# A change to a kernel

A Trainium2 kernel in raw Bass. Each change is traced through the code before it is run; then its result is given, and at the end why.

## The inputs

From the reference program:

~~~python
kernel_name = 'mk_adaln_ffn_d1_seqx_r8_fa1f01'
~~~

The reference program's inputs, by name, type and shape:

~~~text
x: float32 [128, 32, 512]
cond_128: float32 [128, 128]
L0_cond_W0: float32 [128, 128]
L0_cond_b0: float32 [128]
L0_cond_W1: float32 [128, 128]
L0_cond_b1: float32 [128]
L0_cond_W2: float32 [128, 8]
L0_cond_b2: float32 [8]
L0_cond_weight: float32 [8, 32, 32, 1]
L0_cond_bias_k: float32 [8, 32]
L0_ffn_W_base: float32 [512, 512]
L0_ffn_gate_W: float32 [8, 512]
L0_ffn_A: float32 [8, 8, 512]
L0_ffn_B: float32 [8, 512, 8]
~~~

## The kernel

This version passes the check below.

~~~python
import concourse.bass as bass
from concourse import mybir
from contextlib import ExitStack
def adaln_moe_ffn_kernel(nc, x, cond, w0, b0, w1, b1, w2, b2, mix_w, mix_b, w_base, gate_w, lora_a, lora_b, out):
    f32, f32r = mybir.dt.float32, mybir.dt.float32r
    ALU = mybir.AluOpType
    ACT = mybir.ActivationFunctionType
    AX = mybir.AxisListType
    P = 128
    BATCH, CH, D = x.shape
    K = mix_w.shape[0]
    E, R, _ = lora_a.shape
    ER = E * R
    GA = ER + E
    SPT = P // CH
    TILES = BATCH // SPT
    C = D // P
    SLOTS = 4
    GROUPS = TILES // SLOTS
    QUAD = 32
    PARTS = P // QUAD
    HALF = D // 2
    WIDE = D + GA
    LOW = -3.0e38
    OPB = P // CH
    BLOCKS = CH // OPB
    x_tiles = x.rearrange("(t s) c d -> t (s c) d", s=SPT)
    out_tiles = out.rearrange("(t s) c d -> t (s c) d", s=SPT)
    ctx = ExitStack()
    with ctx:
        def sb(name, shape, dt=f32):
            return ctx.enter_context(nc.sbuf_tensor(name, shape, dt))
        def sem(name):
            return ctx.enter_context(nc.semaphore(name))
        ident = sb("ident", [P, P])
        ones = sb("ones", [P, P])
        ones_r = sb("ones_r", [P, P], f32r)
        cond_sb = sb("cond_sb", [P, P])
        condT = sb("condT", [P, P])
        w0_sb = sb("w0_sb", [P, P])
        w1_sb = sb("w1_sb", [P, P])
        w2_sb = sb("w2_sb", [P, K])
        b0_col = sb("b0_col", [P, 1])
        b1_col = sb("b1_col", [P, 1])
        b2_row = sb("b2_row", [1, K])
        h1T = sb("h1T", [P, P])
        h2T = sb("h2T", [P, P])
        att_max = sb("att_max", [P, 1])
        att_neg = sb("att_neg", [P, 1])
        att_exp = sb("att_exp", [P, K])
        att_sum = sb("att_sum", [P, 1])
        att_inv = sb("att_inv", [P, 1])
        att = sb("att", [P, K])
        att_parts = sb("att_parts", [P, PARTS, QUAD])
        attT = sb("attT", [P, BATCH], f32r)
        mix_raw = sb("mix_raw", [P, CH + 1, CH])
        mix_parts = sb("mix_parts", [P, CH + 1, CH], f32r)
        agg_nat = sb("agg_nat", [P, CH + 1, CH])
        warm = sb("warm", [P, 1])
        agg_bd = sb("agg_bd", [P, TILES, SPT, CH])
        agg_b = sb("agg_b", [P, TILES])
        w_nat = sb("w_nat", [P, C, D])
        wT_hi = sb("wT_hi", [P, C, WIDE], f32r)
        wT_lo = sb("wT_lo", [P, C, WIDE], f32r)
        ga_nat = sb("ga_nat", [GA, D])
        b_nat = sb("b_nat", [P, C, ER])
        b_twice = sb("b_twice", [P, C, 2, ER])
        bT_hi = sb("bT_hi", [P, D], f32r)
        bT_lo = sb("bT_lo", [P, D], f32r)
        w_sum = sb("w_sum", [P, D])
        ga_sum = sb("ga_sum", [P, GA])
        x_sb = sb("x_sb", [P, SLOTS, D])
        xb = sb("xb", [P, SLOTS, D])
        xb_part = sb("xb_part", [P, 2, D])
        y_hi = sb("y_hi", [P, 2, C, P], f32r)
        y_lo = sb("y_lo", [P, 2, C, P], f32r)
        ga = sb("ga", [P, GA + 6])
        top8 = sb("top8", [P, 8])
        taken = sb("taken", [P, 8])
        rest = sb("rest", [P, E + 6])
        chosen = sb("chosen", [P, E])
        gap = sb("gap", [P, 2, E])
        gap_exp = sb("gap_exp", [P, 2, E])
        gate = sb("gate", [P, E])
        gate_total = sb("gate_total", [P, 1])
        gate_inv = sb("gate_inv", [P, 1])
        hs = sb("hs", [P, ER])
        hs_parts = sb("hs_parts", [P, 2, 2, ER])
        hsT = sb("hsT", [P, 2, P], f32r)
        o_sb = sb("o_sb", [P, SLOTS, D])
        ps = ctx.enter_context(nc.psum_tensor("ps", [P, 8, 512], f32))
        YT, HT, OA, OB = 0, 2, 4, 6
        ident_ready, ones_ready = sem("ident_ready"), sem("ones_ready")
        raw_zeroed, bd_zeroed, warm_ready = sem("raw_zeroed"), sem("bd_zeroed"), sem("warm_ready")
        fill_step = sem("fill_step")
        cond_in, w0_in, w1_in, w2_in = sem("cond_in"), sem("w0_in"), sem("w1_in"), sem("w2_in")
        mixb_in, b0_in, b1_in, b2_in = sem("mixb_in"), sem("b0_in"), sem("b1_in"), sem("b2_in")
        mix_in, ga_in, b_in = sem("mix_in"), sem("ga_in"), sem("b_in")
        w_in = [sem(f"w_in{a}") for a in range(C)]
        mix_hi_ready, mix_parted, mixb_ready = sem("mix_hi_ready"), sem("mix_parted"), sem("mixb_ready")
        condT_ps, condT_ready = sem("condT_ps"), sem("condT_ready")
        h_ps, h_ready = sem("h_ps"), sem("h_ready")
        logits_ps, att_step, att_exp_ready = sem("logits_ps"), sem("att_step"), sem("att_exp_ready")
        att_ready, attT_ps, attT_ready = sem("att_ready"), sem("attT_ps"), sem("attT_ready")
        wT_ps, w_hi_ready, w_lo_ready = sem("wT_ps"), sem("w_hi_ready"), sem("w_lo_ready")
        gaT_ps, ga_hi_ready, ga_lo_ready = sem("gaT_ps"), sem("ga_hi_ready"), sem("ga_lo_ready")
        b_copied, bT_ps, b_hi_ready, b_lo_ready = sem("b_copied"), sem("bT_ps"), sem("b_hi_ready"), sem("b_lo_ready")
        nat_ps, nat_by_act, nat_by_dve = sem("nat_ps"), sem("nat_by_act"), sem("nat_by_dve")
        aggT_ps, agg_by_act, agg_by_dve = sem("aggT_ps"), sem("agg_by_act"), sem("agg_by_dve")
        aggb_ps, aggb_ready = sem("aggb_ps"), sem("aggb_ready")
        wsum_ps, wsum_ready, gasum_ps, gasum_ready = sem("wsum_ps"), sem("wsum_ready"), sem("gasum_ps"), sem("gasum_ready")
        x_in = [sem(f"x_in{k}") for k in range(SLOTS)]
        stored = [sem(f"stored{k}") for k in range(SLOTS)]
        mixed = sem("mixed")
        yhi_ready, ylo_ready = sem("yhi_ready"), sem("ylo_ready")
        ga_done = sem("ga_done")
        gate_step = sem("gate_step")
        gap_ready, gap_exp_ready = sem("gap_ready"), sem("gap_exp_ready")
        hs_ready, hsT_ps, hsT_ready = sem("hs_ready"), sem("hsT_ps"), sem("hsT_ready")
        lora_done, half_ready, out_ready = sem("lora_done"), sem("half_ready"), sem("out_ready")
        xb_step, xb_ready = sem("xb_step"), sem("xb_ready")
        hs_step = sem("hs_step")
        LINKS = 8
        block = ctx.enter_context(nc.Block())
        @block.sync
        def _(sp):
            sp.dma_start(cond_sb[:], cond).then_inc(cond_in, 16)
            sp.dma_start(w0_sb[:], w0).then_inc(w0_in, 16)
            sp.dma_start(w1_sb[:], w1).then_inc(w1_in, 16)
            sp.dma_start(w2_sb[:], w2).then_inc(w2_in, 16)
            sp.wait_ge(raw_zeroed, 1)
            for q in range(PARTS):
                rows = slice(q * QUAD, q * QUAD + K)
                sp.dma_start(mix_raw[rows, 0:CH, :], mix_w.rearrange("k o i a -> k o (i a)")).then_inc(mix_in, 16)
            for a in range(C):
                sp.dma_start(w_nat[:, a], w_base[a * P:(a + 1) * P, :]).then_inc(w_in[a], 16)
            for q in range(PARTS):
                sp.dma_start(mix_raw[q * QUAD:q * QUAD + K, CH, :], mix_b).then_inc(mixb_in, 16)
            for a in range(C):
                sp.dma_start(b_nat[:, a].rearrange("p (e r) -> p e r", e=E),
                             lora_b.rearrange("e (a p) r -> a p e r", p=P)[a]).then_inc(b_in, 16)
            for k in range(SLOTS):
                sp.dma_start(x_sb[:, k], x_tiles[k]).then_inc(x_in[k], 16)
            def step(t, k, first, last, turn):
                if not first:
                    sp.wait_ge(out_ready, t)
                    sp.dma_start(out_tiles[t - 1], o_sb[:, (k - 1) % SLOTS]).then_inc(stored[(k - 1) % SLOTS], 16)
                if not turn:
                    sp.wait_ge(mixed, t + 1)
                    sp.wait_ge(xb_ready, t + 1)
                    sp.dma_start(x_sb[:, k], x_tiles[t + SLOTS]).then_inc(x_in[k], 16)
            for k in range(SLOTS):
                step(k, k, k == 0, False, False)
            with sp.Fori(1, GROUPS - 1) as g:
                for k in range(SLOTS):
                    step(g * SLOTS + k, k, False, False, False)
            for k in range(SLOTS):
                step((GROUPS - 1) * SLOTS + k, k, False, k == SLOTS - 1, True)
            sp.wait_ge(half_ready, TILES)
            sp.dma_start(out_tiles[TILES - 1][:, HALF:D], o_sb[:, SLOTS - 1, HALF:D]).then_inc(stored[SLOTS - 1], 16)
            sp.wait_ge(out_ready, TILES)
            sp.dma_start(out_tiles[TILES - 1][:, 0:HALF], o_sb[:, SLOTS - 1, 0:HALF]).then_inc(stored[SLOTS - 1], 16)
            for k in range(SLOTS - 1):
                sp.wait_ge(stored[k], 16 * GROUPS)
            sp.wait_ge(stored[SLOTS - 1], 16 * (GROUPS + 1))
        @block.gpsimd
        def _(pool):
            nc.gpsimd.memset(ident[:], 0.0).then_inc(fill_step, 1)
            pool.dma_start(b0_col[:], b0.rearrange("(p a) -> p a", a=1)).then_inc(b0_in, 16)
            pool.wait_ge(fill_step, 1)
            nc.gpsimd.affine_select(out=ident[:], in_=ident[:], compare_op=ALU.not_equal, fill=1.0, base=0,
                                    pattern=[[-1, P]], channel_multiplier=1).then_inc(ident_ready, 1)
            pool.dma_start(b1_col[:], b1.rearrange("(p a) -> p a", a=1)).then_inc(b1_in, 16)
            pool.dma_start(b2_row[:], b2.rearrange("(a k) -> a k", a=1)).then_inc(b2_in, 16)
            nc.gpsimd.memset(ones[:], 1.0).then_inc(ones_ready, 1)
            nc.gpsimd.memset(att_parts[:], 0.0).then_inc(ones_ready, 1)
            nc.gpsimd.memset(ones_r[:].bitcast(f32), 1.0).then_inc(ones_ready, 1)
            pool.dma_start(ga_nat[0:ER, :], lora_a.rearrange("e r d -> (e r) d")).then_inc(ga_in, 16)
            pool.dma_start(ga_nat[ER:GA, :], gate_w).then_inc(ga_in, 16)
            half = TILES // 2
            nc.gpsimd.memset(agg_bd[:, half:TILES], 0.0).then_inc(bd_zeroed, 1)
            pool.wait_ge(mixb_in, 16 * PARTS)
            nc.gpsimd.tensor_copy(mix_parts[:, CH], mix_raw[:, CH]).then_inc(fill_step, 1)
            pool.wait_ge(fill_step, 2)
            los = slice(P // 2, P)
            nc.gpsimd.tensor_tensor(mix_parts[los, CH], mix_raw[los, CH], mix_parts[los, CH].bitcast(f32),
                                    ALU.subtract).then_inc(mixb_ready, 1)
            pool.wait_ge(mixb_ready, 1)
            nc.gpsimd.memset(ga[:], LOW).then_inc(ones_ready, 1)
            nc.gpsimd.memset(taken[:], LOW).then_inc(ones_ready, 1)
            pool.wait_ge(b_in, 16 * C)
            nc.gpsimd.tensor_copy(b_twice[:, :, 0], b_nat[:]).then_inc(b_copied, 1)
            nc.gpsimd.tensor_copy(b_twice[:, :, 1], b_nat[:]).then_inc(b_copied, 1)
            pool.wait_ge(wsum_ready, 1)
            pool.wait_ge(aggb_ready, SPT)
            def step(t, k, turn, peeled):
                pool.wait_ge(x_in[k], 16 * turn + 16)
                nc.gpsimd.tensor_tensor(xb_part[:, k % 2], w_sum[:],
                                        agg_b[:, bass.ds(t, 1)].to_broadcast([P, D]), ALU.mult).then_inc(xb_step, 1)
                pool.wait_ge(xb_step, t + 1)
                if not peeled:
                    pool.wait_ge(out_ready, t - SLOTS + 1)
                nc.gpsimd.tensor_tensor(xb[:, k], xb_part[:, k % 2], x_sb[:, k], ALU.add).then_inc(xb_ready, 1)
            for k in range(SLOTS):
                step(k, k, 0, True)
            with pool.Fori(1, GROUPS) as g:
                for k in range(SLOTS):
                    step(g * SLOTS + k, k, g, False)
        def agg_pieces(o, bank):
            half = BLOCKS // 2
            for s in range(SPT):
                src = ps[o * CH:(o + 1) * CH, 6 + bank, :].rearrange("p (j t s) -> p s t j", s=SPT, t=TILES)[:, s]
                dst = agg_bd[s * CH:(s + 1) * CH, :, s, :] \
                    .rearrange("p t (j o) -> p o t j", o=OPB)[:, o, :, bank * half:(bank + 1) * half]
                yield dst, src
        @block.scalar
        def _(act):
            act.wait_ge(warm_ready, 1)
            nc.scalar.activation(warm[:], warm[:], ACT.Gelu)
            def w_hi(a):
                act.wait_ge(wT_ps, a + 1)
                nc.scalar.activation(wT_hi[:, :, a * P:(a + 1) * P], ps[:, 2 + a % 2, :].rearrange("p (c n) -> p c n", c=C),
                                     ACT.Copy).then_inc(w_hi_ready, 1)
            act.wait_ge(h_ps, 1)
            act.wait_ge(b0_in, 16)
            nc.scalar.activation(h1T[:], ps[:, 0, P:2 * P], ACT.Gelu, bias=b0_col[:]).then_inc(h_ready, 1)
            act.wait_ge(h_ps, 2)
            act.wait_ge(b1_in, 16)
            nc.scalar.activation(h2T[:], ps[:, 0, 2 * P:3 * P], ACT.Gelu, bias=b1_col[:]).then_inc(h_ready, 1)
            act.wait_ge(att_step, 2)
            nc.scalar.activation(att_exp[:], ps[:, 0, 3 * P:3 * P + K], ACT.Exp, bias=att_neg[:],
                                 accum_out=att_sum[:]).then_inc(att_exp_ready, 1)
            w_hi(0)
            w_hi(1)
            act.wait_ge(nat_ps, 1)
            nc.scalar.copy(agg_nat[:, 0:CH // 2].rearrange("p o i -> p (o i)"), ps[:, 4, :]).then_inc(nat_by_act, 1)
            act.wait_ge(nat_ps, 3)
            nc.scalar.copy(agg_nat[:, CH], ps[:, 0, P:P + CH]).then_inc(nat_by_act, 1)
            act.wait_ge(gaT_ps, 1)
            nc.scalar.activation(wT_hi[:, :, D:WIDE], ps[:, 1, 0:C * GA].rearrange("p (c n) -> p c n", c=C),
                                 ACT.Copy).then_inc(ga_hi_ready, 1)
            act.wait_ge(bd_zeroed, 2)
            for bank in range(2):
                act.wait_ge(aggT_ps, bank + 1)
                for o in (2, 3):
                    for dst, src in agg_pieces(o, bank):
                        nc.scalar.copy(dst, src).then_inc(agg_by_act, 1)
            w_hi(2)
            w_hi(3)
            act.wait_ge(aggb_ps, 1)
            for s in range(SPT):
                nc.scalar.copy(agg_b[s * CH:(s + 1) * CH, :], ps[0:CH, 4, 256:256 + BATCH]
                                      .rearrange("p (t s) -> p s t", s=SPT)[:, s]).then_inc(aggb_ready, 1)
            def yhi(t, k):
                act.wait_ge(mixed, t + 1)
                nc.scalar.activation(y_hi[:, k % 2], ps[:, YT + k % 2, :].rearrange("p (c n) -> p c n", c=C),
                                     ACT.Copy).then_inc(yhi_ready, 1)
            def copy_hsT(t, k):
                act.wait_ge(hsT_ps, t + 1)
                nc.scalar.activation(hsT[:, k % 2], ps[:, HT, 0:P], ACT.Copy, scale=2.0).then_inc(hsT_ready, 1)
            yhi(0, 0)
            yhi(1, 1)
            act.wait_ge(bT_ps, 1)
            nc.scalar.activation(bT_hi[:], ps[:, 5, :], ACT.Copy).then_inc(b_hi_ready, 1)
            act.wait_ge(gasum_ps, 1)
            nc.scalar.activation(ga_sum[:], ps[:, 2, P:P + GA], ACT.Copy).then_inc(gasum_ready, 1)
            act.wait_ge(wsum_ps, 1)
            nc.scalar.activation(w_sum[:], ps[:, 3, :], ACT.Copy).then_inc(wsum_ready, 1)
            def step(t, k, first, last):
                if not first:
                    copy_hsT(t - 1, (k - 1) % SLOTS)
                act.wait_ge(gap_ready, t + 1)
                nc.scalar.activation(gap_exp[:, k % 2], gap[:, k % 2], ACT.Exp).then_inc(gap_exp_ready, 1)
                if not last:
                    yhi(t + 2, k)
            for k in range(SLOTS):
                step(k, k, k == 0, False)
            with act.Fori(1, GROUPS - 1) as g:
                for k in range(SLOTS):
                    step(g * SLOTS + k, k, False, False)
            for k in range(SLOTS):
                step((GROUPS - 1) * SLOTS + k, k, False, k >= SLOTS - 2)
            copy_hsT(TILES - 1, SLOTS - 1)
        @block.vector
        def _(dve):
            nc.vector.memset(warm[:], 0.0).then_inc(warm_ready, 1)
            nc.vector.memset(mix_raw[:], 0.0).then_inc(raw_zeroed, 1)
            half = TILES // 2
            nc.vector.memset(agg_bd[:, 0:half // 2], 0.0)
            dve.wait_ge(condT_ps, 1)
            nc.vector.tensor_copy(condT[:], ps[:, 0, 0:P]).then_inc(condT_ready, 1)
            nc.vector.memset(agg_bd[:, half // 2:half], 0.0).then_inc(bd_zeroed, 1)
            def w_lo(a):
                dve.wait_ge(w_hi_ready, a + 1)
                cols = slice(a * P, (a + 1) * P)
                nc.vector.tensor_tensor(wT_lo[:, :, cols], ps[:, 2 + a % 2, :].rearrange("p (c n) -> p c n", c=C),
                                        wT_hi[:, :, cols].bitcast(f32), ALU.subtract).then_inc(w_lo_ready, 1)
            dve.wait_ge(mix_in, 16 * PARTS)
            nc.vector.tensor_copy(mix_parts[:, 0:CH], mix_raw[:, 0:CH]).then_inc(mix_hi_ready, 1)
            dve.wait_ge(mix_hi_ready, 1)
            los, half = slice(P // 2, P), CH // 2
            nc.vector.tensor_tensor(mix_parts[los, 0:half], mix_raw[los, 0:half], mix_parts[los, 0:half].bitcast(f32),
                                    ALU.subtract).then_inc(mix_parted, 1)
            dve.wait_ge(logits_ps, 1)
            nc.vector.reduce_max(att_max[:], ps[:, 0, 3 * P:3 * P + K], AX.X).then_inc(att_step, 1)
            dve.wait_ge(att_step, 1)
            nc.vector.tensor_scalar(att_neg[:], att_max[:], -1.0, None, ALU.mult).then_inc(att_step, 1)
            nc.vector.tensor_tensor(mix_parts[los, half:CH], mix_raw[los, half:CH], mix_parts[los, half:CH].bitcast(f32),
                                    ALU.subtract).then_inc(mix_parted, 1)
            dve.wait_ge(att_exp_ready, 1)
            nc.vector.reciprocal(att_inv[:], att_sum[:]).then_inc(att_step, 1)
            dve.wait_ge(att_step, 3)
            nc.vector.tensor_scalar(att[:], att_exp[:], att_inv[:], None, ALU.mult).then_inc(att_step, 1)
            dve.wait_ge(att_step, 4)
            dve.wait_ge(ones_ready, 2)
            pairs = att_parts[:].rearrange("p (a h) n -> p a h n", h=2)
            twice = att[:].rearrange("p (a n) -> p a n", a=1).to_broadcast([P, 2, K])
            nc.vector.tensor_copy(pairs[:, :, 0, 0:K].bitcast(f32r), twice).then_inc(att_step, 1)
            dve.wait_ge(att_step, 5)
            nc.vector.tensor_tensor(pairs[:, :, 1, 0:K], twice, pairs[:, :, 0, 0:K], ALU.subtract).then_inc(att_ready, 1)
            dve.wait_ge(attT_ps, 1)
            nc.vector.tensor_copy(attT[:], ps[:, 0, 0:BATCH]).then_inc(attT_ready, 1)
            w_lo(0)
            dve.wait_ge(nat_ps, 2)
            nc.vector.tensor_copy(agg_nat[:, CH // 2:CH].rearrange("p o i -> p (o i)"), ps[:, 5, :]).then_inc(nat_by_dve, 1)
            w_lo(1)
            dve.wait_ge(ga_hi_ready, 1)
            nc.vector.tensor_tensor(wT_lo[:, :, D:WIDE], ps[:, 1, 0:C * GA].rearrange("p (c n) -> p c n", c=C),
                                    wT_hi[:, :, D:WIDE].bitcast(f32), ALU.subtract).then_inc(ga_lo_ready, 1)
            dve.wait_ge(bd_zeroed, 2)
            for bank in range(2):
                dve.wait_ge(aggT_ps, bank + 1)
                for o in (0, 1):
                    for dst, src in agg_pieces(o, bank):
                        nc.vector.tensor_copy(dst, src).then_inc(agg_by_dve, 1)
            w_lo(2)
            w_lo(3)
            def ylo(t, k):
                dve.wait_ge(yhi_ready, t + 1)
                nc.vector.tensor_tensor(y_lo[:, k % 2], ps[:, YT + k % 2, :].rearrange("p (c n) -> p c n", c=C),
                                        y_hi[:, k % 2].bitcast(f32), ALU.subtract).then_inc(ylo_ready, 1)
            def link(ins, t, n):
                ins.then_inc(gate_step, 1)
                dve.wait_ge(gate_step, LINKS * t + n)
            def choose(t, k):
                bank, gp = OB + k % 2, k % 2
                scalar = agg_b[:, bass.ds(t, 1)]
                dve.wait_ge(ga_done, t + 1)
                link(nc.vector.scalar_tensor_tensor(
                    out=ga[:, ER:GA], in0=ga_sum[:, ER:GA], scalar=scalar,
                    in1=ps[:, bank, HALF + ER:HALF + GA], op0=ALU.mult, op1=ALU.add), t, 1)
                nc.vector.scalar_tensor_tensor(
                    out=ga[:, 0:ER], in0=ga_sum[:, 0:ER], scalar=scalar,
                    in1=ps[:, bank, HALF:HALF + ER], op0=ALU.mult, op1=ALU.add).then_inc(gate_step, 1)
                link(nc.vector.max(top8[:], ga[:, ER:GA]), t, 3)
                link(nc.vector.tensor_copy(taken[:, 0:2], top8[:, 0:2]), t, 4)
                nc.vector.tensor_scalar(gap[:, gp], ga[:, ER:GA], top8[:, 0:1], None, ALU.subtract).then_inc(gap_ready, 1)
                link(nc.vector.match_replace(rest[:], taken[:], ga[:, ER:GA + 6], LOW), t, 5)
                nc.vector.tensor_tensor(chosen[:], rest[:, 0:E], ga[:, ER:GA], ALU.not_equal).then_inc(gate_step, 1)
            def scale(t, k):
                gp = k % 2
                dve.wait_ge(gate_step, LINKS * t + 6)
                dve.wait_ge(gap_exp_ready, t + 1)
                link(nc.vector.scalar_tensor_tensor(out=gate[:], in0=gap_exp[:, gp], scalar=1.0, in1=chosen[:],
                                                    op0=ALU.mult, op1=ALU.mult, accum_out=gate_total[:]), t, 7)
                link(nc.vector.reciprocal(gate_inv[:], gate_total[:]), t, 8)
                nc.vector.scalar_tensor_tensor(
                    out=hs[:].rearrange("p (e r) -> p e r", e=E), in0=ga[:, 0:ER].rearrange("p (e r) -> p e r", e=E),
                    scalar=gate_inv[:], in1=gate[:].rearrange("p (e a) -> p e a", a=1).to_broadcast([P, E, R]),
                    op0=ALU.mult, op1=ALU.mult).then_inc(hs_step, 1)
                dve.wait_ge(hs_step, 2 * t + 1)
                nc.vector.tensor_copy(hs_parts[:, gp, 0].bitcast(f32r), hs[:]).then_inc(hs_step, 1)
                dve.wait_ge(hs_step, 2 * t + 2)
                nc.vector.tensor_tensor(hs_parts[:, gp, 1], hs[:], hs_parts[:, gp, 0], ALU.subtract).then_inc(hs_ready, 1)
            def finish(t, k, turn, peeled):
                dve.wait_ge(lora_done, 2 * t + 1)
                dve.wait_ge(xb_ready, t + 1)
                if not peeled:
                    dve.wait_ge(stored[k], 16 * turn)
                nc.vector.tensor_tensor(o_sb[:, k, HALF:D], ps[:, OB + k % 2, 0:HALF], xb[:, k, HALF:D],
                                        ALU.add).then_inc(half_ready, 1)
                dve.wait_ge(lora_done, 2 * t + 2)
                nc.vector.tensor_tensor(o_sb[:, k, 0:HALF], ps[:, OA + k % 2, 0:HALF], xb[:, k, 0:HALF],
                                        ALU.add).then_inc(out_ready, 1)
            ylo(0, 0)
            ylo(1, 1)
            dve.wait_ge(b_hi_ready, 1)
            nc.vector.tensor_tensor(bT_lo[:], ps[:, 5, :], bT_hi[:].bitcast(f32), ALU.subtract).then_inc(b_lo_ready, 1)
            dve.wait_ge(gasum_ready, 1)
            dve.wait_ge(aggb_ready, SPT)
            dve.wait_ge(ones_ready, 5)
            def step(t, k, turn, first, last, peeled):
                choose(t, k)
                if last and k == SLOTS - 1:
                    scale(t, k)
                if not first:
                    back = 1 if k == 0 else 0
                    finish(t - 1, (k - 1) % SLOTS, turn - back, peeled)
                if not (last and k == SLOTS - 1):
                    scale(t, k)
                if not last:
                    ylo(t + 2, k)
            for k in range(SLOTS):
                step(k, k, 0, k == 0, False, True)
            for k in range(SLOTS):
                step(SLOTS + k, k, 1, False, False, k == 0)
            with dve.Fori(2, GROUPS - 1) as g:
                for k in range(SLOTS):
                    step(g * SLOTS + k, k, g, False, False, False)
            for k in range(SLOTS):
                step((GROUPS - 1) * SLOTS + k, k, GROUPS - 1, False, k >= SLOTS - 2, False)
            finish(TILES - 1, SLOTS - 1, GROUPS - 1, False)
        @block.tensor
        def _(pe):
            def turn_w(a):
                pe.wait_ge(w_in[a], 16)
                if a >= 2:
                    pe.wait_ge(w_lo_ready, a - 1)
                for c in range(C):
                    last = nc.tensor.transpose(ps[:, 2 + a % 2, c * P:(c + 1) * P], w_nat[:, a, c * P:(c + 1) * P],
                                               ident[:])
                last.then_inc(wT_ps, 1)
            pe.wait_ge(ident_ready, 1)
            pe.wait_ge(cond_in, 16)
            nc.tensor.transpose(ps[:, 0, 0:P], cond_sb[:], ident[:]).then_inc(condT_ps, 1)
            pe.wait_ge(condT_ready, 1)
            pe.wait_ge(w0_in, 16)
            nc.tensor.matmul(ps[:, 0, P:2 * P], w0_sb[:], condT[:], start=True, stop=True).then_inc(h_ps, 1)
            pe.wait_ge(h_ready, 1)
            pe.wait_ge(w1_in, 16)
            nc.tensor.matmul(ps[:, 0, 2 * P:3 * P], w1_sb[:], h1T[:], start=True, stop=True).then_inc(h_ps, 1)
            pe.wait_ge(h_ready, 2)
            pe.wait_ge(w2_in, 16)
            pe.wait_ge(b2_in, 16)
            pe.wait_ge(ones_ready, 1)
            nc.tensor.matmul(ps[:, 0, 3 * P:3 * P + K], h2T[:], w2_sb[:], start=True, stop=False)
            nc.tensor.matmul(ps[:, 0, 3 * P:3 * P + K], ones[0:1, :], b2_row[:], start=False, stop=True).then_inc(logits_ps, 1)
            turn_w(0)
            turn_w(1)
            pe.wait_ge(att_ready, 1)
            nc.tensor.transpose(ps[:, 0, 0:BATCH], att_parts[:].rearrange("p a n -> p (a n)"), ident[:]).then_inc(attT_ps, 1)
            pe.wait_ge(attT_ready, 1)
            pe.wait_ge(mix_parted, 2)
            half = CH // 2
            nc.tensor.matmul(ps[:, 4, :], attT[:], mix_parts[:, 0:half].rearrange("p o i -> p (o i)"),
                             start=True, stop=True).then_inc(nat_ps, 1)
            nc.tensor.matmul(ps[:, 5, :], attT[:], mix_parts[:, half:CH].rearrange("p o i -> p (o i)"),
                             start=True, stop=True).then_inc(nat_ps, 1)
            pe.wait_ge(mixb_ready, 1)
            nc.tensor.matmul(ps[:, 0, P:P + CH], attT[:], mix_parts[:, CH], start=True, stop=True).then_inc(nat_ps, 1)
            pe.wait_ge(ga_in, 32)
            for c in range(C):
                last = nc.tensor.transpose(ps[:, 1, c * GA:(c + 1) * GA], ga_nat[:, c * P:(c + 1) * P],
                                           ident[0:GA, 0:GA])
            last.then_inc(gaT_ps, 1)
            for j in range(BLOCKS):
                if j == 0:
                    pe.wait_ge(nat_by_act, 1)
                if j == BLOCKS // 2:
                    pe.wait_ge(nat_by_dve, 1)
                last = nc.tensor.transpose(ps[:, 6 + j // 4, (j % 4) * P:(j % 4 + 1) * P],
                                           agg_nat[:, j * OPB:(j + 1) * OPB].rearrange("p o i -> p (o i)"), ident[:])
                if (j + 1) % (BLOCKS // 2) == 0:
                    last.then_inc(aggT_ps, 1)
            pe.wait_ge(nat_by_act, 2)
            nc.tensor.transpose(ps[0:CH, 4, 256:256 + BATCH], agg_nat[:, CH], ident[:]).then_inc(aggb_ps, 1)
            turn_w(2)
            turn_w(3)
            pe.wait_ge(b_copied, 2)
            for a in range(C):
                last = nc.tensor.transpose(ps[:, 5, a * P:(a + 1) * P], b_twice[:, a].rearrange("p h n -> p (h n)"), ident[:])
            last.then_inc(bT_ps, 1)
            def mix(t, k, turn):
                pe.wait_ge(x_in[k], 16 * turn + 16)
                rhs = agg_bd[:].rearrange("p t s o -> p t (s o)")[:, bass.ds(t, 1), :].rearrange("p t n -> p (t n)")
                for c in range(C):
                    last = nc.tensor.matmul(ps[:, YT + k % 2, c * P:(c + 1) * P], x_sb[:, k, c * P:(c + 1) * P],
                                            rhs, start=True, stop=True)
                last.then_inc(mixed, 1)
            def base(t, k, out, cols, terms=range(3)):
                for term in terms:
                    if term == 2:
                        pe.wait_ge(ylo_ready, t + 1)
                    y, w = (y_lo if term == 2 else y_hi), (wT_lo if term == 1 else wT_hi)
                    for c in range(C):
                        last = nc.tensor.matmul(out, y[:, k % 2, c], w[:, c, cols], start=(term == 0 and c == 0),
                                                stop=(term == 2 and c == C - 1))
                return last
            def lora(t, k):
                pe.wait_ge(hsT_ready, t + 1)
                for bank, cols in ((OB, slice(HALF, D)), (OA, slice(0, HALF))):
                    out = ps[:, bank + k % 2, 0:HALF]
                    nc.tensor.matmul(out, hsT[:, k % 2], bT_hi[:, cols], start=False, stop=False, skip_group_check=True)
                    nc.tensor.matmul(out, hsT[:, k % 2], bT_lo[:, cols], start=False, stop=True,
                                     skip_group_check=True).then_inc(lora_done, 1)
            def turn_hs(t, k):
                pe.wait_ge(hs_ready, t + 1)
                nc.tensor.transpose(ps[:, HT, 0:P], hs_parts[:, k % 2].rearrange("p h n -> p (h n)"),
                                    ident[:]).then_inc(hsT_ps, 1)
            def sum_rows(out, cols):
                for c in range(C):
                    nc.tensor.matmul(out, ones_r[:], wT_hi[:, c, cols], start=(c == 0), stop=False)
                    last = nc.tensor.matmul(out, ones_r[:], wT_lo[:, c, cols], start=False, stop=(c == C - 1))
                return last
            def step(t, k, turn, first, last, peeled):
                if first:
                    pe.wait_ge(w_lo_ready, C)
                pe.wait_ge(yhi_ready, t + 1)
                if not peeled:
                    pe.wait_ge(half_ready, t - 1)
                base(t, k, ps[:, OB + k % 2, 0:HALF + GA], slice(HALF, WIDE)).then_inc(ga_done, 1)
                if first:
                    sum_rows(ps[:, 2, P:P + GA], slice(D, WIDE)).then_inc(gasum_ps, 1)
                    sum_rows(ps[:, 3, :], slice(0, D)).then_inc(wsum_ps, 1)
                    pe.wait_ge(aggb_ready, SPT)
                else:
                    turn_hs(t - 1, (k - 1) % SLOTS)
                if peeled and not first:
                    pe.wait_ge(b_lo_ready, 1)
                if not peeled:
                    pe.wait_ge(out_ready, t - 1)
                out, cols = ps[:, OA + k % 2, 0:HALF], slice(0, HALF)
                split = 1 if last else 2
                base(t, k, out, cols, range(split))
                if not first:
                    lora(t - 1, (k - 1) % SLOTS)
                base(t, k, out, cols, range(split, 3))
                if not last:
                    mix(t + 2, (k + 2) % SLOTS, turn + (1 if k >= SLOTS - 2 else 0))
            pe.wait_ge(agg_by_act, 4 * SPT)
            pe.wait_ge(agg_by_dve, 4 * SPT)
            mix(0, 0, 0)
            pe.wait_ge(ga_lo_ready, 1)
            mix(1, 1, 0)
            pe.wait_ge(ones_ready, 3)
            for k in range(SLOTS):
                step(k, k, 0, k == 0, False, k < 2)
            with pe.Fori(1, GROUPS - 1) as g:
                for k in range(SLOTS):
                    step(g * SLOTS + k, k, g, False, False, False)
            for k in range(SLOTS):
                step((GROUPS - 1) * SLOTS + k, k, GROUPS - 1, False, k >= SLOTS - 2, False)
            turn_hs(TILES - 1, SLOTS - 1)
            lora(TILES - 1, SLOTS - 1)
_INS = ["x", "cond_128", "L0_cond_W0", "L0_cond_b0", "L0_cond_W1", "L0_cond_b1", "L0_cond_W2", "L0_cond_b2",
        "L0_cond_weight", "L0_cond_bias_k", "L0_ffn_W_base", "L0_ffn_gate_W", "L0_ffn_A", "L0_ffn_B"]
def kernel(**inputs):
    import numpy as _np
    import concourse.bacc as _bacc
    from concourse import mybir as _mybir
    from concourse.bass_utils import run_bass_kernel_spmd as _run
    nc = _bacc.Bacc("TRN2", target_bir_lowering=False, num_devices=1)
    arrays, args = {}, []
    for name in _INS:
        a = _np.ascontiguousarray(inputs[name])
        arrays[f"in_{name}_dram"] = a
        args.append(nc.dram_tensor(f"in_{name}_dram", a.shape, _mybir.dt.from_np(a.dtype), kind="ExternalInput").ap())
    args.append(nc.dram_tensor("out_dram", inputs["x"].shape, _mybir.dt.float32, kind="ExternalOutput").ap())
    adaln_moe_ffn_kernel(nc, *args)
    r = _run(nc, [arrays], core_ids=[0])
    return r.results[0]["out_dram"]
~~~

## The check

Each version is built for the chip and then run in the instruction-level simulator with its race detector on. The run must end, and the outputs must be finite and agree with the reference within bounds. A version can fail by a data race, a semaphore race, a deadlock, NaN or inf, wrong values, a read of memory that it has not written, or a refusal by the build. The simulator fills memory that was never written with NaN and refuses most reads of bytes that still belong to an earlier tile.

## Change 1, to the kernel above

~~~diff
--- before.py
+++ after.py
@@ -24,6 +24,7 @@
     LOW = -3.0e38
     OPB = P // CH
     BLOCKS = CH // OPB
+    FIRST, OTHERS = slice(0, 2), slice(2, TILES)
     x_tiles = x.rearrange("(t s) c d -> t (s c) d", s=SPT)
     out_tiles = out.rearrange("(t s) c d -> t (s c) d", s=SPT)
     ctx = ExitStack()
@@ -206,12 +207,11 @@
             with pool.Fori(1, GROUPS) as g:
                 for k in range(SLOTS):
                     step(g * SLOTS + k, k, g, False)
-        def agg_pieces(o, bank):
-            half = BLOCKS // 2
+        def agg_pieces(o, tiles):
             for s in range(SPT):
-                src = ps[o * CH:(o + 1) * CH, 6 + bank, :].rearrange("p (j t s) -> p s t j", s=SPT, t=TILES)[:, s]
-                dst = agg_bd[s * CH:(s + 1) * CH, :, s, :] \
-                    .rearrange("p t (j o) -> p o t j", o=OPB)[:, o, :, bank * half:(bank + 1) * half]
+                src = ps[o * CH:(o + 1) * CH, 4:6, :].rearrange("p a n -> p (a n)") \
+                    .rearrange("p (j t s) -> p s t j", s=SPT, t=TILES)[:, s, tiles]
+                dst = agg_bd[s * CH:(s + 1) * CH, :, s, :].rearrange("p t (j o) -> p o t j", o=OPB)[:, o, tiles]
                 yield dst, src
         @block.scalar
         def _(act):
@@ -240,17 +240,14 @@
             nc.scalar.activation(wT_hi[:, :, D:WIDE], ps[:, 1, 0:C * GA].rearrange("p (c n) -> p c n", c=C),
                                  ACT.Copy).then_inc(ga_hi_ready, 1)
             act.wait_ge(bd_zeroed, 2)
-            for bank in range(2):
-                act.wait_ge(aggT_ps, bank + 1)
+            act.wait_ge(aggT_ps, 1)
+            def spread(tiles):
                 for o in (2, 3):
-                    for dst, src in agg_pieces(o, bank):
+                    for dst, src in agg_pieces(o, tiles):
                         nc.scalar.copy(dst, src).then_inc(agg_by_act, 1)
+            spread(FIRST)
             w_hi(2)
             w_hi(3)
-            act.wait_ge(aggb_ps, 1)
-            for s in range(SPT):
-                nc.scalar.copy(agg_b[s * CH:(s + 1) * CH, :], ps[0:CH, 4, 256:256 + BATCH]
-                                      .rearrange("p (t s) -> p s t", s=SPT)[:, s]).then_inc(aggb_ready, 1)
             def yhi(t, k):
                 act.wait_ge(mixed, t + 1)
                 nc.scalar.activation(y_hi[:, k % 2], ps[:, YT + k % 2, :].rearrange("p (c n) -> p c n", c=C),
@@ -259,9 +256,14 @@
                 act.wait_ge(hsT_ps, t + 1)
                 nc.scalar.activation(hsT[:, k % 2], ps[:, HT, 0:P], ACT.Copy, scale=2.0).then_inc(hsT_ready, 1)
             yhi(0, 0)
+            act.wait_ge(aggb_ps, 1)
+            for s in range(SPT):
+                nc.scalar.copy(agg_b[s * CH:(s + 1) * CH, :], ps[0:CH, 7, 0:BATCH]
+                                      .rearrange("p (t s) -> p s t", s=SPT)[:, s]).then_inc(aggb_ready, 1)
+            spread(OTHERS)
             yhi(1, 1)
             act.wait_ge(bT_ps, 1)
-            nc.scalar.activation(bT_hi[:], ps[:, 5, :], ACT.Copy).then_inc(b_hi_ready, 1)
+            nc.scalar.activation(bT_hi[:], ps[:, 7, :], ACT.Copy).then_inc(b_hi_ready, 1)
             act.wait_ge(gasum_ps, 1)
             nc.scalar.activation(ga_sum[:], ps[:, 2, P:P + GA], ACT.Copy).then_inc(gasum_ready, 1)
             act.wait_ge(wsum_ps, 1)
@@ -328,11 +330,12 @@
             nc.vector.tensor_tensor(wT_lo[:, :, D:WIDE], ps[:, 1, 0:C * GA].rearrange("p (c n) -> p c n", c=C),
                                     wT_hi[:, :, D:WIDE].bitcast(f32), ALU.subtract).then_inc(ga_lo_ready, 1)
             dve.wait_ge(bd_zeroed, 2)
-            for bank in range(2):
-                dve.wait_ge(aggT_ps, bank + 1)
+            dve.wait_ge(aggT_ps, 1)
+            def spread(tiles):
                 for o in (0, 1):
-                    for dst, src in agg_pieces(o, bank):
+                    for dst, src in agg_pieces(o, tiles):
                         nc.vector.tensor_copy(dst, src).then_inc(agg_by_dve, 1)
+            spread(FIRST)
             w_lo(2)
             w_lo(3)
             def ylo(t, k):
@@ -383,9 +386,10 @@
                 nc.vector.tensor_tensor(o_sb[:, k, 0:HALF], ps[:, OA + k % 2, 0:HALF], xb[:, k, 0:HALF],
                                         ALU.add).then_inc(out_ready, 1)
             ylo(0, 0)
+            spread(OTHERS)
             ylo(1, 1)
             dve.wait_ge(b_hi_ready, 1)
-            nc.vector.tensor_tensor(bT_lo[:], ps[:, 5, :], bT_hi[:].bitcast(f32), ALU.subtract).then_inc(b_lo_ready, 1)
+            nc.vector.tensor_tensor(bT_lo[:], ps[:, 7, :], bT_hi[:].bitcast(f32), ALU.subtract).then_inc(b_lo_ready, 1)
             dve.wait_ge(gasum_ready, 1)
             dve.wait_ge(aggb_ready, SPT)
             dve.wait_ge(ones_ready, 5)
@@ -458,18 +462,13 @@
                     pe.wait_ge(nat_by_act, 1)
                 if j == BLOCKS // 2:
                     pe.wait_ge(nat_by_dve, 1)
-                last = nc.tensor.transpose(ps[:, 6 + j // 4, (j % 4) * P:(j % 4 + 1) * P],
+                last = nc.tensor.transpose(ps[:, 4 + j // 4, (j % 4) * P:(j % 4 + 1) * P],
                                            agg_nat[:, j * OPB:(j + 1) * OPB].rearrange("p o i -> p (o i)"), ident[:])
-                if (j + 1) % (BLOCKS // 2) == 0:
-                    last.then_inc(aggT_ps, 1)
+            last.then_inc(aggT_ps, 1)
             pe.wait_ge(nat_by_act, 2)
-            nc.tensor.transpose(ps[0:CH, 4, 256:256 + BATCH], agg_nat[:, CH], ident[:]).then_inc(aggb_ps, 1)
+            nc.tensor.transpose(ps[0:CH, 7, 0:BATCH], agg_nat[:, CH], ident[:]).then_inc(aggb_ps, 1)
             turn_w(2)
             turn_w(3)
-            pe.wait_ge(b_copied, 2)
-            for a in range(C):
-                last = nc.tensor.transpose(ps[:, 5, a * P:(a + 1) * P], b_twice[:, a].rearrange("p h n -> p (h n)"), ident[:])
-            last.then_inc(bT_ps, 1)
             def mix(t, k, turn):
                 pe.wait_ge(x_in[k], 16 * turn + 16)
                 rhs = agg_bd[:].rearrange("p t s o -> p t (s o)")[:, bass.ds(t, 1), :].rearrange("p t n -> p (t n)")
@@ -506,17 +505,24 @@
                 if first:
                     pe.wait_ge(w_lo_ready, C)
                 pe.wait_ge(yhi_ready, t + 1)
+                if peeled and not first:
+                    pe.wait_ge(b_lo_ready, 1)
                 if not peeled:
                     pe.wait_ge(half_ready, t - 1)
                 base(t, k, ps[:, OB + k % 2, 0:HALF + GA], slice(HALF, WIDE)).then_inc(ga_done, 1)
                 if first:
+                    pe.wait_ge(b_copied, 2)
+                    pe.wait_ge(aggb_ready, SPT)
+                    for a in range(C):
+                        last = nc.tensor.transpose(ps[:, 7, a * P:(a + 1) * P],
+                                                   b_twice[:, a].rearrange("p h n -> p (h n)"), ident[:])
+                    last.then_inc(bT_ps, 1)
                     sum_rows(ps[:, 2, P:P + GA], slice(D, WIDE)).then_inc(gasum_ps, 1)
                     sum_rows(ps[:, 3, :], slice(0, D)).then_inc(wsum_ps, 1)
-                    pe.wait_ge(aggb_ready, SPT)
+                    pe.wait_ge(agg_by_act, 4 * SPT)
+                    pe.wait_ge(agg_by_dve, 4 * SPT)
                 else:
                     turn_hs(t - 1, (k - 1) % SLOTS)
-                if peeled and not first:
-                    pe.wait_ge(b_lo_ready, 1)
                 if not peeled:
                     pe.wait_ge(out_ready, t - 1)
                 out, cols = ps[:, OA + k % 2, 0:HALF], slice(0, HALF)
@@ -527,8 +533,8 @@
                 base(t, k, out, cols, range(split, 3))
                 if not last:
                     mix(t + 2, (k + 2) % SLOTS, turn + (1 if k >= SLOTS - 2 else 0))
-            pe.wait_ge(agg_by_act, 4 * SPT)
-            pe.wait_ge(agg_by_dve, 4 * SPT)
+            pe.wait_ge(agg_by_act, 2 * SPT)
+            pe.wait_ge(agg_by_dve, 2 * SPT)
             mix(0, 0, 0)
             pe.wait_ge(ga_lo_ready, 1)
             mix(1, 1, 0)
~~~

### Trace

1. The diff, hunk by hunk.
 - New `FIRST`, `OTHERS` = slices 0:2 and 2:TILES.
 - `agg_pieces` now takes a tile range and reads `ps[..., 4:6, :]` instead of one of banks 6/7.
 - ACT: one wait `aggT_ps` 1, `spread(FIRST)`; the `agg_b` copies move after `yhi(0)` and read bank 7; `spread(OTHERS)` comes before `yhi(1)`; `bT_hi` reads bank 7.
 - DVE: the same split, `OTHERS` after `ylo(0)`; `bT_lo` reads bank 7.
 - PE: agg transposes go to banks 4/5 with a single `aggT_ps`; the bias transpose goes to bank 7; the bT transposes move into step 0, bank 7; the `b_lo_ready` wait moves before the OB `base`; counts are 2*SPT before `mix(0)` and 4*SPT before OA.

2. Shapes. One 512-column bank holds `w_sum`, so D=512, C=4, HALF=256. `ps[:, 4, :]` holds CH/2*CH = 512, so CH=32 and SPT=4. `attT` has BATCH columns taken from a 128-wide transpose, so BATCH=128 and TILES=32; GROUPS=8, OPB=4, BLOCKS=8. The doubled b block fills 128 columns, so ER=64; with E=8, GA=72.

3. Do the new views address the right elements? Block j is written at bank 4+j//4, column (j%4)*128 + batch. Flattening banks 4:6 gives column j*128 + t*4 + s, which is `(j t s)` with s=4, t=32, j=8. After `[:, s, tiles]` the source is [32, t, 8]: for FIRST [32, 2, 8], for OTHERS [32, 30, 8]. The destination `p o t j` cut by `[:, o, tiles]` has the same shape, and output channel 4j+o matches partition block o. For j=7, o=3, t=31, s=3: source column 1023, channel 31. The mapping is exact.

4. Is a read over two banks by one ACT or DVE instruction legal? "Advanced Engine Details and Errata" in the Trainium skill says that TRN2 lets one instruction read multiple PSUM banks. Banks 4 and 5 are adjacent in the same partition, and the free pattern has two dims. Legal.

5. Banks 4 and 5 first held the nat matmuls. Can a transpose overwrite them before they are read? Transpose j=0 follows `pe.wait_ge(nat_by_act, 1)`, set by the ACT copy out of bank 4. j=4 follows `nat_by_dve` 1, set by the DVE copy out of bank 5. Bank 5 is not written by j=0..3. Closed. ACT and DVE read either bank only after `aggT_ps` 1, on the last (j=7) transpose; the TensorE page says matmuls complete in program order, so all eight are in.

6. ACT and DVE read banks 4/5 at once. ACT takes o=2,3 (partitions 64-127), DVE o=0,1 (0-63). The PSUM page makes collision a matter of bank × 32-partition quadrant, and these quadrants are disjoint.

7. Counts. One `spread` is 2 values of o × 4 of s = 8 increments. PE waits 8 = 2*SPT on each semaphore before `mix(0)`, 16 = 4*SPT in step 0. Each semaphore has one producer whose queue is FIFO, so value 8 means the FIRST pieces. `mix(0)` and `mix(1)` read `agg_bd` tiles 0 and 1; OTHERS writes tiles 2..31, whose columns begin after both. `mix(2)` ends step 0, after the wait for 16; `mix(3)` and later follow it. The zeroing of `agg_bd` is covered by `bd_zeroed` 2 ahead of both spreads.

8. Can PE write bank 4 or 5 while OTHERS still reads? After `mix(0)` (bank 0) and `mix(1)` (bank 1), step 0 writes OB = bank 6, then bT in 7, sums in 2 and 3. OA = bank 4 comes after `agg_by_act` 16 and `agg_by_dve` 16. Bank 5 is first written as OA in step 1. Ordered.

9. Bank 7. Its first writer is the bias transpose on partitions 0-31. ACT reads it after `aggb_ps` 1 and gives `aggb_ready` 4. PE waits for `aggb_ready` SPT before the bT transposes. ACT reads bT after `bT_ps`; DVE subtracts after `b_hi_ready` and raises `b_lo_ready`. Step 1's OB is bank 6+1 = 7: is it held back? `if peeled and not first: pe.wait_ge(b_lo_ready, 1)` now stands before that `base`. Step 1 is peeled (k<2) and not first. This also covers `lora(0)` reading `bT_hi` and `bT_lo`. Steps 2 onward come later on the same queue.

10. Do `agg_b` readers still follow its writes? DVE waits `aggb_ready` SPT before `choose(0)`; Pool waits it after `wsum_ready`. `b_twice` is complete at `b_copied` 2, still waited before its transposes. The bT move takes with it only that wait, which is kept. Banks 0 and 1 before `mix(0)`/`mix(1)`: `nat_by_act` 2 and `attT_ready` guard bank 0, `ga_lo_ready` guards bank 1.

11. Is there a cycle? ACT: FIRST, `w_hi(2)`, `w_hi(3)`, then `yhi(0)` needs `mixed` 1. PE reaches `mix(0)` after `turn_w(2)` and `turn_w(3)`, which need `w_lo_ready` 1 and 2, both produced by DVE before its spread. PE's wait for 8 needs only FIRST. Step 0 needs `w_lo_ready` 4, `yhi_ready` 1 and `ylo_ready` 1; DVE gives `ylo(0)` before OTHERS. Then `aggb_ready` 4 comes from ACT, which needs only `mixed` 1 and the earlier `aggb_ps`. `bT_ps` then frees ACT after `yhi(1)` (`mixed` 2, already issued). The wait for 16 needs OTHERS, which on neither engine waits for anything after `mix`. Step 1 needs `b_lo_ready`: DVE passes `ylo(1)` and `b_hi_ready`, both available. `hs_ready` 1 needs `ga_done` 1, `gasum_ready` and `gap_exp_ready`; ACT gets there once PE has issued the sums in step 0. No cycle.

12. Later trips. `mix(2)` overwrites bank 0 after `ylo_ready` 1 was waited in step 0's term 2, and `yhi` precedes `ylo`. Step 2 writes bank 6 after `half_ready` 1 and bank 4 after `out_ready` 1. Middle step t=10: `half_ready` 9 and `out_ready` 9 cover tile 8 in the same banks. The last step, t=31, waits for 30, covering tile 29. The accumulation in bank 6 opened by step 0 is untouched by bT, which sits in bank 7, so `lora(0)` adds onto valid sums.

13. Weighing: nothing found fails. The riskiest new access is step 1's OB `base` into bank 7 while bT is being evacuated, closed by the moved `pe.wait_ge(b_lo_ready, 1)`; next is OA in bank 4 against OTHERS, closed by the 4*SPT waits in step 0. The version is expected to pass.

Verdict before the run: it passes the check (chance of passing: 92 in 100).

### Result

The version deadlocked.

~~~text
DeadlockException: Deadlock detected!
simulate(): machine quiescent with 56 timeline(s) still parked — deadlock:
  core 0 I-1293: parked on SemWait { wait: SyncWait { sync_type: semaphore, id: 173, ant_name: Some("hsT_ready"), wait_mode: sem_ge_imm, wait_value: Some(1), wait_reg: None }, receive_overhead_ns: 29 }
  core 0 I-255: parked on SemWait { wait: SyncWait { sync_type: semaphore, id: 176, ant_name: Some("out_ready"), wait_mode: sem_ge_reg, wait_value: None, wait_reg: Some("Pool_tmp_252") }, receive_overhead_ns: 35 }
  core 0 I-357: parked on SemWait { wait: SyncWait { sync_type: semaphore, id: 164, ant_name: Some("mixed"), wait_mode: sem_ge_imm, wait_value: Some(3), wait_reg: None }, receive_overhead_ns: 8 }
~~~

## Trying a fix

PE's `lora(0)` in step 1 wants `hsT_ready` 1; ACT's `yhi(2, 0)` wants `mixed` 3; Pool's loop wants `out_ready`, by a register whose value is not printed. The change moved the bT loop into PE's `step`, where `last = nc.tensor.transpose(...)` overwrites the parameter `last`. In step 0 it becomes a truthy instruction, so `split` is 1 and `if not last: mix(t + 2, ...)` emits no `mix(2)`. `mixed` stays 2; the next increment, from `mix(3)`, stands behind `lora(0)`. ACT gives `hsT_ready` in `copy_hsT(0)`, behind `yhi(2)`: a circle. The parameter must keep False. Another name for the instruction supplies that without moving anything; the `last` in `base`, `mix` and `sum_rows` is local and harmless.

~~~diff
--- before.py
+++ after.py
@@ -515,7 +515,7 @@
                     pe.wait_ge(aggb_ready, SPT)
                     for a in range(C):
-                        last = nc.tensor.transpose(ps[:, 7, a * P:(a + 1) * P],
-                                                   b_twice[:, a].rearrange("p h n -> p (h n)"), ident[:])
-                    last.then_inc(bT_ps, 1)
+                        turned = nc.tensor.transpose(ps[:, 7, a * P:(a + 1) * P],
+                                                     b_twice[:, a].rearrange("p h n -> p (h n)"), ident[:])
+                    turned.then_inc(bT_ps, 1)
                     sum_rows(ps[:, 2, P:P + GA], slice(D, WIDE)).then_inc(gasum_ps, 1)
                     sum_rows(ps[:, 3, :], slice(0, D)).then_inc(wsum_ps, 1)
~~~

With `last` still False, step 0 emits both early terms and `mix(2)`, so `mixed` reaches 3 before `lora(0)` and ACT can go on to `copy_hsT(0)`. The rename adds no wait or increment. What remains is a fault hidden by the deadlock: wrong values from the two-bank reads or `spread(OTHERS)`, or something behind the parked waits. Those touch disjoint tiles, bank 4 waits for both counts of 16, and bank 7 waits for `b_lo_ready`, so passing is likely. Chance of passing: 93 in 100.

The patched version passed the check.

The run confirms that the renamed variable ends the deadlock and that no fault behind it fails the check; the patched version was not run on a chip. The patch cures the fault: step 0 emits `mix(2)` again. The statement that the rename adds no wait or increment holds for the edited lines only: the emitted program regains `mix(2)`, with its wait on `x_in[2]` and its increment of `mixed`. The patch gives up no part of the change. Renaming the parameter `last` of `step`, with its two uses, would be another place to mend.

## Why change 1 failed

The deciding rule is Python scoping, read from the code: an assignment inside a function body rebinds the parameter of that name for every later line of the same call, and a flag tested after it sees the new object. Before the change the bT loop stood in the block function, outside `step`, where its `last` could not touch the parameter. A chip would hang too (not run): by the code, the emitted program lacks the matmuls of `mix(2)`, whose `mixed` increment the scalar engine waits for before it raises the `hsT_ready` that `lora(0)` needs.

The trace in hindsight. Step 7 went wrong first: "`mix(2)` ends step 0, after the wait for 16". It assumed that `if not last:` still saw the `False` passed by `step(k, k, 0, k == 0, False, k < 2)`. Following each assigned name from the added loop down to `split` and `if not last:` would have shown the slip.

Step 10 examined the moved loop and said that it takes only the `b_copied` wait with it, missing the assignment. Step 11's "No cycle" followed ACT as far as the sums but not on to `yhi(2)`. Step 12 again relied on the missing `mix(2)`. The bank, view and count checks in steps 3 to 9 otherwise hold, apart from that sentence in step 7. Step 2's E=8 was stated without derivation; the lines there give only `ER` = 64, and the verdict does not depend on the split.

To carry over. When kernel-building code moves into another Python function, check each name it assigns against that function's parameters and local names and their later uses. Then recount the increments actually emitted on the branch where the code runs.
